# A change to a kernel

A Trainium2 kernel in raw Bass for eight cores. Each change is traced through the code before it is run; then its result is given, and at the end why.

## The inputs

From the reference program:

~~~python
kernel_name = 'mk_flamingo_gated_d2_seqx_r4_b06db5'
~~~

The reference program's inputs, by name, type and shape, before any split over the cores:

~~~text
x: float32 [16, 128, 256]
ctx_1024: float32 [16, 128, 256]
g_xattn: float32 [2]
g_ffn: float32 [2]
L0_xattn_W_Q: float32 [256, 1024]
L0_xattn_W_K: float32 [256, 1024]
L0_xattn_W_V: float32 [256, 1024]
L0_xattn_W_O: float32 [1024, 256]
L0_ffn_gate_w: float32 [32, 256]
L0_ffn_gate_up_w: float32 [32, 256, 256]
L0_ffn_down_w: float32 [32, 256, 128]
L1_xattn_Wq: float32 [256, 256]
L1_xattn_bq: float32 [256]
L1_xattn_Wk: float32 [256, 256]
L1_xattn_bk: float32 [256]
L1_xattn_Wv: float32 [256, 256]
L1_xattn_bv: float32 [256]
L1_ffn_router_w: float32 [4, 256]
L1_ffn_rn_g: float32 [256]
L1_ffn_rn_b: float32 [256]
L1_ffn_w1: float32 [4, 256, 512]
L1_ffn_ln_g: float32 [4, 512]
L1_ffn_ln_b: float32 [4, 512]
L1_ffn_w2: float32 [4, 512, 256]
L1_ffn_on_g: float32 [256]
L1_ffn_on_b: float32 [256]
~~~

## The kernel

This version passes the check below. Parts that the changes do not touch are left out, as marked.

~~~python
import itertools
from contextlib import ExitStack
import concourse.bass as bass
from concourse import mybir
F32 = mybir.dt.float32
F32R = mybir.dt.float32r
ALU = mybir.AluOpType
ACT = mybir.ActivationFunctionType
AX_X = mybir.AxisListType.X
CORES = 8
P = 128
D = 256
KC = D // P
SEQS, SEQ = 16, 128
TILES = SEQS // CORES
TOK = TILES * SEQ
HEADS, DH = 16, 64
HD = HEADS * DH
CH = HD // P
UH = 8
UNITS = TILES * HEADS // UH
UC = UH // 2
EXPERTS, TOPK, XD = 32, 8, 128
UP = KC * 2 * XD
EW = UP + D
PAIRS = EXPERTS // 2
RAW_SLOTS = 3
SPLIT_SLOTS = 8
WK_PARTS, WQ_PARTS = ((0, 1), (1, 2), (2, 4), (4, 6), (6, 8)), ((0, 2), (2, 4), (4, 6), (6, 8))
WQ_POOL = 2
H_SLOTS = 3
# ... lines 32 to 38 stand in the diff
EPS_LN = 1e-5
EPS_GATE = 1e-8
PASSES = ((0, 0), (0, 1), (1, 0))
UNITS_H = [(0, 0), (1, 0), (0, 1), (1, 1)] + [(e, t) for e in range(2, E1) for t in range(TILES)]
UNIT_NO = {unit: i for i, unit in enumerate(UNITS_H)}
NORMS = ([("A", 2)] + [(f"{n}{t}", 1) for n in "BC" for t in range(TILES)] + [("H00", 1), ("H10", 1), ("R", 2)]
         + [(f"H{e}{t}", 1) for e, t in UNITS_H[2:]] + [(f"O{t}", 1) for t in range(TILES)])
NORM_NO = {name: n for n, (name, _) in enumerate(NORMS)}
COLUMNS = [norm for norm in NORMS if norm[0] != "R"] + [("R", 2)]
NORM_AT = {name: sum(k for _, k in COLUMNS[:n]) for n, (name, _) in enumerate(COLUMNS)}
NORM_TILES = sum(k for _, k in NORMS)
NARROW = ("g", "gate", "router", "bq", "bk", "rn_g", "rn_b", "ln_g", "ln_b")
SMALL = {"g": 4, "gate": KC * EXPERTS, "router": KC * E1, "bq": KC, "bk": KC, "rn_g": KC, "rn_b": KC,
         "ln_g": E1 * HC1, "ln_b": E1 * HC1, "bv": D, "on_g": D, "on_b": D}
RING_JOBS = ([f"K{i}" for i in range(CH // 2)] + [f"Q{i}" for i in range(CH // 2)] + [f"V{n}" for n in range(4)]
             + ["CK", "LG"]
             + ["XC0", "CP0", "XC1", "XD0", "CP1", "XD1"]
             + [f"Z{e}{h}" for e in range(E1) for h in range(2)])
def program(nc, dram):
    with ExitStack() as stack:
# ... lines 59 to 67 left out
        def sems(names):
            return [stack.enter_context(nc.semaphore(n)) for n in names.split()]
# ... lines 70 to 88 left out
        gate = sb("gate", [P, KC, 2, EXPERTS], F32R)
        rscaled, rsums = sb("rscaled", [P, KC, 2, E1]), sb("rsums", [P, E1])
        rg = sb("rg", [P, KC, 2, E1], F32R)
        blogits, rlogits = sb("blogits", [P, TILES, EXPERTS]), sb("rlogits", [P, TILES, E1])
        sb("spare_line", [P, 8])
        dlogits = sb("dlogits", [P, TILES, E1])
# ... lines 95 to 107 left out
        ve, rstd, shift = (sb(n, [P, NORM_TILES]) for n in ("ve", "rstd", "shift"))
# ... lines 109 to 111 left out
        blog, brest, share = (sb(n, [P, TILES, EXPERTS]) for n in ("blog", "brest", "share"))
        below, above = (sb(n, [P, TILES, EXPERTS]) for n in ("below", "above"))
# ... lines 114 to 118 left out
        dw = sb("dw", [P, TILES, E1])
# ... lines 120 to 138 left out
        with ExitStack() as d:
            wd_raw = {n: sb(f"{n}_raw", [P, E1, KC * H1], F32, d) for n in ("w1", "w2")}
            w1 = pair("w1", [P, E1, KC * H1], d)
            z = sb("z", [P, 2, TILES, H1], F32, d)
            a32 = sb("a32", [P, 4, 2, TOK], F32, d)
            oacc, xb, oz, out = (sb(n, [P, TILES, D], F32, d) for n in ("oacc", "xb", "oz", "outs"))
# ... lines 145 to 161 left out
        with ExitStack() as c:
            w2 = pair("w2", [P, E1, HC1 * D], c)
            half_line(c)
            xdT = pair("xdT", [P, KC, TOK], c)
            ax = pair("ax", [P, 4, 2, TOK], c)
# ... lines 167 to 171 left out
        py = [bank(f"py{n}") for n in range(2)]
        x_in, wo_in, ak_in, av_in, aq_in, small_in, rows_in, w1_in, w2_in, out_done = sems(
            "x_in wo_in ak_in av_in aq_in small_in rows_in w1_in w2_in out_done")
        ctx_in, wv_in = sems("ctx_in0 ctx_in1"), sems("wv_in0 wv_in1")
        wk_in, wq_in = (sems(" ".join(f"{n}_in{c}" for c, _ in parts)) for n, parts in (("wk", WK_PARTS), ("wq", WQ_PARTS)))
        moe_in = sems(" ".join(f"moe_in{n}" for n in range(RAW_SLOTS)))
        const_done, tg_done, job_done, warm_done = sems("const_done tg_done job_done warm_done")
        st_done, mv_done, ve_done, rstd_done, shift_done, xn_done = sems("st_done mv_done ve_done rstd_done shift_done xn_done")
        ctx_hi, ctx_lo, xa_turned, xa_hi, wv_high, wv_split, wo_high, wo_split, c_hi, c_lo = sems(
            "ctx_high ctx_split xa_turned xa_hi wv_high wv_split wo_high wo_split c_high c_split")
        o_hi = sems("o_hi0 o_hi1 o_hi2 o_hi3")
        wq_high, wq_split = (sems(" ".join(f"{n}{c}" for c, _ in WQ_PARTS)) for n in ("wq_high", "wq_split"))
        kq_out, xa_out, s_done, neg_done, exp_done, rinv_done, vs_done, pv_done, o_out, o_done, xa_upd = sems(
            "kq_out xa_out s_done neg_done exp_done rinv_done vs_done pv_done o_out o_done xa_upd")
        xb_turned, xb_hi, xb_lo, gate_hi, gate_lo, blog_done, bsilu_done, b_step, share_done = sems(
            "xb_turned xb_hi xb_lo gate_hi gate_lo blog_done bsilu_done b_step share_done")
        whi_done, wlo_done, g_done, u_done, silu_done, h32_done, hhi_done, hlo_done, down_done = sems(
            "whi_done wlo_done g_done u_done silu_done h32_done hhi_done hlo_done down_done")
        y_done = sems("y_done0 y_done1")
        ckm_out, cv_done, cv_out, bq_done, xc_out, cs_done, cneg_done, cexp_done, cinv_done, cm_done, bv_done, cp_out, cu_done, xc_upd = sems(
            "ckm_out cv_done cv_out bq_done xc_out cs_done cneg_done cexp_done cinv_done cm_done bv_done cp_out cu_done xc_upd")
        ast_done, amv_done, aq_centred, vst_done, vmv_done, cv_centred, xc_centred, cscaled_done, cmean_done, bq_keys, bqk_out, dst_done, dmv_done, eps_done = sems(
# ... lines 194 to 201 stand in the diff
        taken = {f"K{i}": (kq_out, i + 1) for i in range(CH // 2)} | {f"Q{i}": (kq_out, CH // 2 + i + 1) for i in range(CH // 2)}
        taken |= {f"V{n}": (vs_done, n + 1) for n in range(4)}
        taken |= {"CK": (ckm_out, KC), "LG": (blog_done, 1)}
        for t in range(TILES):
            taken |= {f"XC{t}": (xc_out, t + 1), f"CP{t}": (cp_out, t + 1),
                      f"XD{t}": (xd_lo, t + 1)}
        taken |= {f"Z{e}{h}": (a32_done, 4 * e + 2 * h + 2) for e in range(E1) for h in range(2)}
        def bank_of(name):
            return ring[(job_no[name] + 1) % 2]
        def done_value(name):
            return job_no[name] + 1
        def at_tile(t):
            return slice(t * P, t * P + P)
        def attended_bank(u):
            return sc[0] if u == UNITS - 1 else py[0]
        def second_bank(e, t):
            return sc[0][:, 0:D] if (e, t) == (E1 - 1, 1) else py[e % 2][:, t * D:t * D + D]
# ... lines 219 to 222 left out
        def down_bank(e, t):
            return (*py, *ring)[(e + t * (e == EXPERTS - 1)) % 4][:, t * D:t * D + D]
# ... lines 225 to 229 left out
        def _(sp):
            for name, parts, sem in (("wk", WK_PARTS, wk_in), ("wq", WQ_PARTS, wq_in)):
                for n, ((c0, c1), landed) in enumerate(zip(parts, sem)):
                    sp.dma_start(w[name][:, c0:c1, :, :], dram[f"{name}{n}"]).then_inc(landed, 16)
                    if name == "wk" and c1 == 4:
                        sp.dma_start(x[:, :, :], dram["x"]).then_inc(x_in, 16)
            narrow = sum(SMALL[n] for n in NARROW)
            sp.dma_start(small[:, 0:narrow], dram["narrow"]).then_inc(small_in, 16)
            for half in range(2):
                sp.dma_start(w["wv"][:, :, half * 512:half * 512 + 512], dram[f"wv{half}"]).then_inc(wv_in[half], 16)
            sp.dma_start(wo[:, :, :], dram["wo"]).then_inc(wo_in, 16)
            sp.dma_start(cw["ak"][:, :, :], dram["ak"]).then_inc(ak_in, 16)
            sp.dma_start(cw["av"][:, :, :], dram["av"]).then_inc(av_in, 16)
            sp.dma_start(aq[:, :, :], dram["aq"]).then_inc(aq_in, 16)
            sp.dma_start(small[:, narrow:], dram["rows"]).then_inc(rows_in, 16)
            for p in range(PAIRS):
                if p >= RAW_SLOTS:
                    sp.wait_ge(wlo_done, 2 * (p - RAW_SLOTS) + 2)
                sp.dma_start(moe_raw[:, p % RAW_SLOTS, :, :], dram["moe"][p, :, :, :]).then_inc(moe_in[p % RAW_SLOTS], 16)
                if p == RAW_SLOTS + 3:
                    sp.wait_ge(o_done, TILES)
                if p in W1_AFTER:
                    e = W1_AFTER.index(p)
                    sp.dma_start(wd_raw["w1"][:, e, :], dram["w1"][e, :, :]).then_inc(w1_in, 16)
# ... lines 254 to 260 stand in the diff
        def _(pool):
            pool.memset(ones[:, :], 1.0).then_inc(const_done, 1)
            pool.memset(ident[:, :], 0.0).then_inc(const_done, 1)
            pool.memset(neghalf[:, :], -0.5).then_inc(const_done, 1)
            pool.memset(minus_one[:, :], -1.0).then_inc(const_done, 1)
            pool.memset(eps_ln[:, :], EPS_LN).then_inc(const_done, 1)
            pool.wait_ge(const_done, 5)
            pool.affine_select(out=ident[:, :], in_=ident[:, :], compare_op=ALU.not_equal, fill=1.0, base=0,
                               pattern=[[-1, P]], channel_multiplier=1).then_inc(const_done, 1)
            def rsqrt(name):
                pool.wait_ge(ve_done, NORM_NO[name] + 1)
                n, k = NORM_AT[name], dict(NORMS)[name]
                pool.tensor_tensor(rstd[:, n:n + k], ve[:, n:n + k], neghalf[:, 0:k], ALU.pow).then_inc(rstd_done, 1)
# ... lines 274 to 284 left out
            for n, (c0, c1) in enumerate(WQ_PARTS[:WQ_POOL]):
# ... lines 286 to 297 left out
            for n, name in enumerate(("ak", "av")):
# ... lines 299 to 301 left out
            for t in range(TILES):
                weights_lo(2 * t)
                weights_lo(2 * t + 1)
                rsqrt(f"B{t}")
                pool.wait_ge(xn_done, NORM_AT[f"B{t}"] + 1)
            for e in range(2 * TILES, EXPERTS):
                weights_lo(e)
            for e in range(E1):
                dense_lo(e)
            def second_lo(e, quarter=None):
                pool.wait_ge(w2_hi, e + 1)
                n = HC1 * D // 4
                at = slice(None) if quarter is None else slice(quarter * n, quarter * n + n)
# ... lines 315 to 329 stand in the diff
                act.dma_start(ctxT[:, k, :], dram[f"ctxT{k}"]).then_inc(ctx_in[k], 16)
            def weights_hi(e):
                act.wait_ge(moe_in[e // 2 % RAW_SLOTS], 16 * (e // 2 // RAW_SLOTS + 1))
                if e >= SPLIT_SLOTS:
                    act.wait_ge(down_done, TILES * (e - SPLIT_SLOTS + 1))
                act.activation(moe[0][:, e % SPLIT_SLOTS, :], moe_raw[:, e // 2 % RAW_SLOTS, e % 2, :], ACT.Copy).then_inc(whi_done, 1)
            def exps(u, halves=range(2)):
                b, c0 = unit(u)
                act.wait_ge(neg_done, u + 1)
                for j in halves:
                    for c in range(UC):
                        ins = act.activation(probs[:, b, 2 * (c0 + c) + j, :], sc[2 * (u % 2) + j][:, at_tile(c)], ACT.Exp,
                                             bias=neg[:, u, c, j:j + 1], accum_out=sums[:, u, c, j:j + 1])
                if 1 in halves:
                    ins.then_inc(exp_done, 1)
            def keys_out(i):
                act.wait_ge(job_done, done_value(f"K{i}"))
                act.activation(kT[:, 2 * i:2 * i + 2, :], bank_of(f"K{i}")[:, :].rearrange("p (c n) -> p c n", c=2), ACT.Copy
                               ).then_inc(kq_out, 1)
            def queries_out(i):
                act.wait_ge(job_done, done_value(f"Q{i}"))
                act.activation(qT[:, 2 * i:2 * i + 2, :], bank_of(f"Q{i}")[:, :].rearrange("p (c n) -> p c n", c=2), ACT.Copy,
                               scale=DH ** -0.5).then_inc(kq_out, 1)
            def query_weights_hi(n):
                c0, c1 = WQ_PARTS[n]
                act.wait_ge(wq_in[n], 16)
                act.activation(wq[0][:, c0:c1, :, :], w["wq"][:, c0:c1, :, :], ACT.Copy).then_inc(wq_high[n], 1)
            def attended_hi(u):
                b, c0 = unit(u)
                act.wait_ge(pv_done, u + 1)
                act.activation(oT_parts[0][:, c0:c0 + UC, at_tile(b)], attended_bank(u)[:, :].rearrange("p (c n) -> p c n", c=UC),
                               ACT.Copy).then_inc(o_hi[u], 1)
            def c_weights_hi(parts, name, landed):
                act.wait_ge(landed, 16)
                act.activation(parts[0][:, :, :], cw[name][:, :, :], ACT.Copy).then_inc(c_hi, 1)
# ... lines 365 to 369 left out
            act.activation(xaT[0][:, :, :], sc[0][:, :].rearrange("p (k n) -> p k n", k=KC), ACT.Copy).then_inc(xa_hi, 1)
# ... lines 371 to 379 left out
            act.activation(gate[:, :, 0, :], gate_raw, ACT.Copy).then_inc(gate_hi, 1)
# ... lines 381 to 397 left out
            act.activation(vec["bv"], vec["bv"], ACT.Copy, scale=tg[:, 1:2]).then_inc(bv_done, 1)
            weights_hi(4)
            def x_b_hi(t):
                act.wait_ge(xb_turned, t + 1)
                act.activation(xbT[0][:, :, at_tile(t)], py[0][:, t * D:t * D + D].rearrange("p (k n) -> p k n", k=KC),
                               ACT.Copy).then_inc(xb_hi, 1)
# ... lines 404 to 413 left out
            act.activation(cmT[:, :, :], sc[3][:, :].rearrange("p (c n) -> p c n", c=KC), ACT.Copy, scale=D ** -0.5).then_inc(ckm_out, 1)
            def x_hi(name, dst, t, sem):
                act.wait_ge(job_done, done_value(name))
                act.activation(dst[0][:, :, at_tile(t)], bank_of(name)[:, 0:D].rearrange("p (k n) -> p k n", k=KC),
                               ACT.Copy).then_inc(sem, 1)
            for e in range(EXPERTS):
# ... lines 420 to 423 left out
                if e == 0:
# ... lines 425 to 427 left out
                    act.activation(above[:, :, :], blog[:, :, :], ACT.Silu, scale=minus_one[:, 0:1]).then_inc(bsilu_done, 1)
                if e == 1:
                    weights_hi(SPLIT_SLOTS - 1)
                if e >= 2 and e + SPLIT_SLOTS - 2 < EXPERTS:
                    weights_hi(e + SPLIT_SLOTS - 2)
                act.wait_ge(h32_done, e + 1)
                if e >= H_SLOTS:
                    act.wait_ge(down_done, TILES * (e - H_SLOTS + 1))
                act.activation(hx[0][:, e % H_SLOTS, :], h_bank(e), ACT.Copy).then_inc(hhi_done, 1)
                if 0 <= e - DENSE_FROM < E1:
                    n = e - DENSE_FROM
                    act.wait_ge(w1_in, 16 * E1)
                    act.activation(w1[0][:, n, :], wd_raw["w1"][:, n, :], ACT.Copy).then_inc(wd_hi, 1)
                if 0 <= e - SECOND_FROM < E1:
                    n = e - SECOND_FROM
                    act.wait_ge(w2_in, 16 * E1)
                    act.wait_ge(wlo_done, EXPERTS)
                    act.activation(w2[0][:, n, :], wd_raw["w2"][:, n, :], ACT.Copy).then_inc(w2_hi, 1)
            act.activation(warm[:, 1:2], neghalf[:, 0:1], ACT.Exp).then_inc(warm_done, 1)
            def x_c(t):
                act.wait_ge(job_done, done_value(f"XC{t}"))
                act.activation(xcT[:, :, at_tile(t)], bank_of(f"XC{t}")[:, 0:D].rearrange("p (k n) -> p k n", k=KC),
                               ACT.Copy).then_inc(xc_out, 1)
# ... lines 451 to 454 left out
            def c_turned(t):
                act.wait_ge(job_done, done_value(f"CP{t}"))
                act.activation(cpT[:, t, :], bank_of(f"CP{t}")[:, 0:P], ACT.Copy).then_inc(cp_out, 1)
            def fold(n):
                act.activation(vec[n], vec[n], ACT.Copy, scale=tg[:, 3:4]).then_inc(fold_done, 1)
            act.wait_ge(bq_keys, TILES)
            act.activation(bqk[:, :, :], sc[0][:, P:3 * P].rearrange("p (t n) -> p t n", t=TILES), ACT.Copy).then_inc(bqk_out, 1)
# ... lines 462 to 471 left out
            def normalise(i):
                e, t = UNITS_H[i]
                at = NORM_AT[f"H{e}{t}"]
                act.wait_ge(shift_done, i + 1)
                if e >= 2:
                    act.wait_ge(job_done, done_value(f"Z{e - 2}1"))
                act.activation(z[:, e % 2, t, :], hidden_bank(i)[:, :], ACT.Identity, scale=rstd[:, at:at + 1],
                               bias=shift[:, at:at + 1]).then_inc(z_done, 1)
            def relu(e):
                for h in range(2):
                    name, n = f"Z{e}{h}", 2 * e + h
                    act.wait_ge(job_done, done_value(name))
                    if n >= 4:
                        act.wait_ge(ax_lo, n - 3)
                    for c in range(2):
# ... lines 487 to 492 stand in the diff
            act.activation(dex[:, :, 0:E1], dlog[:, :, 0:E1], ACT.Exp).then_inc(dex_done, 1)
            relu(0)
            relu(1)
            normalise(4)
            normalise(5)
            relu(2)
            normalise(6)
            normalise(7)
            relu(3)
            def last_root(t):
                n = NORM_AT[f"O{t}"]
# ... lines 504 to 511 stand in the diff
                n, k = NORM_AT[name], dict(NORMS)[name]
                for t in range(k):
                    if ready is not None:
                        dve.wait_ge(*ready(t))
                    dve.bn_stats(stats[:, n + t, :], src(t)).then_inc(st_done, 1)
            def reduced(name, eps=EPS_LN):
                n, k = NORM_AT[name], dict(NORMS)[name]
                for t in range(k):
                    dve.wait_ge(st_done, n + t + 1)
                    dve.bn_aggr(mv[:, n + t, :], stats[:, n + t, :]).then_inc(mv_done, 1)
                dve.wait_ge(mv_done, n + k)
                dve.tensor_scalar(ve[:, n:n + k], mv[:, n:n + k, 1], eps, None, ALU.add).then_inc(ve_done, 1)
# ... lines 524 to 526 left out
            def normed(name, dst, src, sem):
                dve.wait_ge(rstd_done, NORM_NO[name] + 1)
                for t in range(dict(NORMS)[name]):
                    n = NORM_AT[name] + t
                    dve.tensor_scalar(dst(t), src(t), mv[:, n, 0:1], rstd[:, n:n + 1], ALU.subtract, ALU.mult).then_inc(sem, 1)
# ... lines 532 to 548 left out
            for n, (c0, c1) in enumerate(WQ_PARTS):
# ... lines 550 to 557 left out
            def small_weights():
                dve.wait_ge(small_in, 16)
                for n, by in enumerate(("rn_g", "rn_b")):
                    dve.tensor_tensor(rscaled[:, :, n, :], router, vec[by].unsqueeze(2).broadcast_to([P, KC, E1]), ALU.mult
                                      ).then_inc(rscaled_done, 1)
                dve.tensor_scalar(bq_wide[:, :, :], vec["bq"].unsqueeze(2).broadcast_to([P, KC, P]), D ** -0.5, None, ALU.mult
# ... lines 564 to 579 left out
            def scale_values(u):
# ... lines 581 to 586 left out
                dve.tensor_tensor(vs[:, b, at].rearrange("p (h n) -> p h n", h=UH), bank_of(f"V{u}")[:, :].rearrange("p (h n) -> p h n", h=UH),
                                  rinv[:, u, :, :].rearrange("p c j -> p (c j)").unsqueeze(2).broadcast_to([P, UH, DH]),
                                  ALU.mult).then_inc(vs_done, 1)
# ... lines 590 to 595 left out
            def add_attention(b):
                dve.wait_ge(o_done, b + 1)
                dve.scalar_tensor_tensor(x[:, b, :], py[1][:, b * D:b * D + D], tg[:, 0:1], x[:, b, :],
                                         ALU.mult, ALU.add).then_inc(xa_upd, 1)
# ... lines 600 to 602 left out
            def x_b_lo(t):
                x_lo("XB", py[0][:, t * D:t * D + D].rearrange("p (k n) -> p k n", k=KC), t, xb_hi, xb_lo, xbT)
# ... lines 605 to 620 left out
                dve.wait_ge(ast_done, k + 1)
                dve.bn_aggr(amv[:, k, :], astats[:, k, :]).then_inc(amv_done, 1)
            attended_out(1)
            scale_values(2)
            dve.wait_ge(amv_done, KC)
            for k in range(KC):
                dve.tensor_scalar(aq[:, k, :], aq[:, k, :], amv[:, k, 0:1], None, ALU.subtract).then_inc(aq_centred, 1)
            scale_values(3)
            dve.wait_ge(tg_done, 1)
            add_attention(0)
            attended_out(2)
            x_b(0)
            attended_out(3)
# ... lines 634 to 639 stand in the diff
                                     vec["bv"].unsqueeze(1).broadcast_to([P, TILES, D]), ALU.mult, ALU.add).then_inc(cv_out, 1)
# ... lines 641 to 647 stand in the diff
                    dve.bn_aggr(vmv[:, t, :], vstats[:, t, :]).then_inc(vmv_done, 1)
            def values_centred(t):
                dve.wait_ge(vmv_done, TILES)
                dve.tensor_scalar(cv[:, t, 0:D], cv[:, t, 0:D], vmv[:, t, 0:1], None, ALU.subtract).then_inc(cv_centred, 1)
            def values_mean_column():
                dve.tensor_copy(cv[:, :, D:D + 1], vmv[:, :, 0:1]).then_inc(cv_centred, 1)
            steps = [0]
            def step(ins, sem=b_step):
                steps[0] += 1
                ins.then_inc(sem, 1)
                dve.wait_ge(sem, steps[0])
            def over(a, n):
                return a[:, :].unsqueeze(2).broadcast_to([P, TILES, n])
            def routing():
                dve.wait_ge(job_done, done_value("LG"))
                halves_of = bank_of("LG")[:, 0:2 * TILES * EXPERTS].rearrange("p (t h e) -> p t e h", h=2, e=EXPERTS)
                step(dve.tensor_reduce(blogits[:, :, :], halves_of, AX_X, ALU.add))
                step(dve.tensor_reduce(bneg[:, :], blogits[:, :, :], AX_X, ALU.max, negate=True))
                dve.scalar_tensor_tensor(blog[:, :, :], blogits[:, :, :], -1.0, over(bneg, EXPERTS), ALU.add, ALU.add).then_inc(blog_done, 1)
            def largest():
                dve.wait_ge(bsilu_done, 2)
                step(dve.reciprocal(above[:, :, :], above[:, :, :]))
                step(dve.scalar_tensor_tensor(bex, below[:, :, :], -1.0, above[:, :, :], ALU.mult, ALU.mult))
# ... lines 671 to 676 left out
            def over_sum():
                step(dve.tensor_reduce(btotal[:, :], btop[:, :, :], AX_X, ALU.add))
                step(dve.reciprocal(binv[:, :], btotal[:, :]))
            def shares():
                step(dve.scalar_tensor_tensor(chosen, brest[:, :, :], 0.0, bex, ALU.is_lt, ALU.mult))
                dve.scalar_tensor_tensor(share[:, :, :], chosen, tg[:, 2:3], over(binv, EXPERTS), ALU.mult, ALU.mult).then_inc(share_done, 1)
                dve.wait_ge(share_done, 1)
            def add_expert(e, t):
                dve.wait_ge(down_done, TILES * e + (t + 1 if e == EXPERTS - 1 else TILES))
                if e:
                    dve.wait_ge(y_done[t], e)
                dve.scalar_tensor_tensor(x[:, t, :], down_bank(e, t), share[:, t, e:e + 1], x[:, t, :],
                                         ALU.mult, ALU.add).then_inc(y_done[t], 1)
            routing()
            for e in range(EXPERTS):
# ... lines 692 to 695 left out
                dve.tensor_tensor(h_bank(e), silu[:, e % 2, :], sc[2 + e % 2][:, 0:TOK], ALU.mult).then_inc(h32_done, 1)
# ... lines 697 to 714 left out
            def measured_c(t):
                measured(f"C{t}", lambda _: x[:, t, :], lambda _: (y_done[t], EXPERTS))
            def centred_c(t):
                dve.tensor_scalar(xn[:, t, :], x[:, t, :], mv[:, NORM_AT[f"C{t}"], 0:1], None, ALU.subtract).then_inc(xc_centred, 1)
            def scores_c(t):
                n = NORM_AT[f"C{t}"]
                dve.wait_ge(cs_done, t + 1)
                dve.wait_ge(rstd_done, NORM_NO[f"C{t}"] + 1)
                dve.wait_ge(bqk_out, 1)
                dve.scalar_tensor_tensor(sc[t][:, 3 * P:4 * P], sc[t][:, 0:P], rstd[:, n:n + 1], bqk[:, t, :],
                                         ALU.mult, ALU.add).then_inc(cscaled_done, 1)
                dve.wait_ge(cscaled_done, t + 1)
                dve.tensor_reduce(cneg[:, t:t + 1], sc[t][:, 3 * P:4 * P], AX_X, ALU.max, negate=True).then_inc(cneg_done, 1)
            def over_sum_c(t):
                dve.wait_ge(cexp_done, t + 1)
                dve.reciprocal(cinv[:, t:t + 1], csums[:, t:t + 1]).then_inc(cinv_done, 1)
            def add_c(t):
                dve.wait_ge(cinv_done, t + 1)
                dve.wait_ge(xc_centred, t + 1)
                dve.wait_ge(cu_done, t + 1)
                dve.scalar_tensor_tensor(xn[:, t, :], py[t][:, 0:D], cinv[:, t:t + 1], xn[:, t, :],
                                         ALU.mult, ALU.add).then_inc(xc_upd, 1)
            def mean_c(t):
                dve.scalar_tensor_tensor(cmean[:, t:t + 1], py[t][:, D:D + 1], cinv[:, t:t + 1], mv[:, NORM_AT[f"C{t}"], 0:1],
                                         ALU.mult, ALU.add).then_inc(cmean_done, 1)
            def moments_d(t):
# ... lines 741 to 745 left out
                dve.tensor_scalar(eps_h[:, t:t + 1], dmv[:, t, 1:2], EPS_LN, EPS_LN, ALU.add, ALU.mult).then_inc(eps_done, 1)
            def x_d_lo(t):
                x_lo(f"XD{t}", halves(f"XD{t}"), t, xd_hi, xd_lo, xdT)
            def hidden_measured(i):
                e, t = UNITS_H[i]
                measured(f"H{e}{t}", lambda _: hidden_bank(i)[:, :], lambda _: (hid_done, i + 1))
# ... lines 752 to 755 left out
            def hidden_shift(i):
                e, t = UNITS_H[i]
                n = NORM_AT[f"H{e}{t}"]
                dve.wait_ge(rstd_done, NORM_NO[f"H{e}{t}"] + 1)
                dve.scalar_tensor_tensor(shift[:, n:n + 1], mv[:, n, 0:1], -1.0, rstd[:, n:n + 1], ALU.mult, ALU.mult
                                         ).then_inc(shift_done, 1)
            r = NORM_AT["R"]
            def router_scale():
                dve.wait_ge(eps_done, TILES)
                for t in range(TILES):
                    ins = dve.tensor_scalar(ve[:, r + t:r + t + 1], dmv[:, t, 1:2], eps_h[:, t:t + 1], None, ALU.add)
                ins.then_inc(ve_done, 1)
            add_expert(EXPERTS - 2, 0)
            add_expert(EXPERTS - 1, 0)
# ... lines 770 to 796 stand in the diff
            hidden_reduced(1)
            router_scale()
            hidden_measured(2)
            hidden_shift(1)
            hidden_reduced(2)
            hidden_measured(3)
            hidden_shift(2)
            hidden_reduced(3)
            dve.wait_ge(rstd_done, NORM_NO["R"] + 1)
            dve.wait_ge(logits_done, 1)
            dve.tensor_reduce(rlogits[:, :, :], py[1][:, 0:2 * TILES * E1].rearrange("p (t h e) -> p t e h", h=2, e=E1), AX_X, ALU.add
                              ).then_inc(rlogits_done, 1)
            dve.wait_ge(rlogits_done, 1)
            dve.wait_ge(rsum_done, 1)
            for t in range(TILES):
                dve.scalar_tensor_tensor(dlogits[:, t, :], rlogits[:, t, :], rstd[:, r + t:r + t + 1],
                                         rsums[:, :], ALU.mult, ALU.add).then_inc(dlogits_done, 1)
# ... lines 814 to 817 left out
            dve.tensor_tensor(dlog[:, :, 0:E1], dlogits[:, :, :], over(dneg, E1), ALU.add).then_inc(dlog_done, 1)
            dve.wait_ge(fold_done, 2)
            dve.wait_ge(cmean_done, TILES)
            for t in range(TILES):
                dve.scalar_tensor_tensor(xb[:, t, :], xn[:, t, :], cmean[:, t:t + 1], vec["on_b"], ALU.add, ALU.add).then_inc(xb_done, 1)
# ... lines 823 to 830 left out
            step(dve.tensor_reduce(dz[:, :], dex[:, :, 0:E1], AX_X, ALU.add), d_step)
            step(dve.tensor_reduce(dtop2[:, :], dtop[:, :, 0:2], AX_X, ALU.add), d_step)
            step(dve.scalar_tensor_tensor(dden[:, :], dz[:, :], EPS_GATE, dtop2[:, :], ALU.mult, ALU.add), d_step)
            step(dve.reciprocal(dinv[:, :], dden[:, :]), d_step)
            step(dve.scalar_tensor_tensor(dw[:, :, :], drest[:, :, 0:E1], 0.0, dex[:, :, 0:E1], ALU.is_lt, ALU.mult), d_step)
            step(dve.tensor_tensor(dw[:, :, :], dw[:, :, :], over(dinv, E1), ALU.mult), d_step)
            def add_second(e, tiles=range(TILES)):
                for t in tiles:
                    dve.wait_ge(second_done, 2 * e + (t + 1 if e == E1 - 1 else 2))
                    if e:
                        dve.wait_ge(oacc_done, TILES * (e - 1) + t + 1)
                    y = second_bank(e, t)
                    if e == 0:
                        ins = dve.tensor_scalar(oacc[:, t, :], y, dw[:, t, e:e + 1], None, ALU.mult)
                    else:
                        ins = dve.scalar_tensor_tensor(oacc[:, t, :], y, dw[:, t, e:e + 1], oacc[:, t, :], ALU.mult, ALU.add)
                    ins.then_inc(oacc_done, 1)
# ... lines 848 to 858 stand in the diff
            hidden_measured(5)
            hidden_shift(4)
            hidden_reduced(5)
            hidden_split(0)
            hidden_shift(5)
            hidden_split(1)
            hidden_measured(6)
            hidden_reduced(6)
            hidden_measured(7)
            hidden_shift(6)
            hidden_reduced(7)
            add_second(0)
            hidden_shift(7)
            hidden_split(2)
            add_second(1)
            hidden_split(3)
            add_second(2)
            def last_moments(t):
                add_second(E1 - 1, (t,))
                measured(f"O{t}", lambda _: oacc[:, t, :], lambda _: (oacc_done, TILES * (E1 - 1) + t + 1))
                n = NORM_AT[f"O{t}"]
                dve.wait_ge(st_done, n + 1)
                dve.bn_aggr(mv[:, n, :], stats[:, n, :]).then_inc(mv_done, 1)
                dve.wait_ge(mv_done, n + 1)
            def centred(t):
# ... lines 884 to 902 stand in the diff
            def turn(name):
                n = job_no[name]
                if n >= 2:
                    pe.wait_ge(*taken[RING_JOBS[n - 2]])
                return bank_of(name)
            def product32(out, stationary, moving, chunks):
                for k in range(chunks):
                    ins = pe.matmul(out, stationary(k), moving(k), start=k == 0, stop=k == chunks - 1)
                return ins
            def product(out, stationary, moving, chunks):
                for k in range(chunks):
                    for n, (p, q) in enumerate(PASSES):
# ... lines 915 to 994 left out
            def outs(b, half):
# ... lines 996 to 999 left out
                for c in range(half * UC, half * UC + UC):
                    for n, (p, q) in enumerate(PASSES):
# ... lines 1002 to 1005 left out
            def x_b(t):
                pe.wait_ge(xn_done, NORM_AT[f"B{t}"] + 1)
# ... lines 1008 to 1040 left out
            def router_logits(t):
# ... lines 1042 to 1045 left out
                ins = both_halves(bank_of("LG")[:, 2 * t * EXPERTS:2 * (t + 1) * EXPERTS], lambda p, k: xbT[p][:, k, at_tile(t)], gate, EXPERTS)
# ... lines 1047 to 1073 left out
            def first_gate():
                pe.wait_ge(wlo_done, 1)
                pe.wait_ge(xb_hi, TILES)
                for n, (p, q) in enumerate(((0, 0), (1, 0), (0, 1))):
# ... lines 1078 to 1083 left out
            def down(e):
                s = e % SPLIT_SLOTS
                pe.wait_ge(hlo_done, e + 1)
                if e >= 4:
                    for done in y_done:
# ... lines 1089 to 1093 left out
                for t in range(TILES):
                    if e == EXPERTS - 1 and t:
                        for done in y_done:
                            pe.wait_ge(done, e - 2)
                    product(down_bank(e, t), lambda p, _: hx[p][:, e % H_SLOTS, at_tile(t)],
                            lambda q, _: moe[q][:, s, UP:EW], 1).then_inc(down_done, 1)
            for e in range(EXPERTS):
                gate_up(e)
                if 2 <= e < EXPERTS - 1:
                    down(e - 2)
                if e >= EXPERTS - 2:
                    down(e - 1)
            pe.wait_ge(bq_done, 1)
            pe.wait_ge(silu_done, EXPERTS - 1)
            for t in range(TILES):
                product32(sc[0][:, (t + 1) * P:(t + 2) * P], lambda k: bq_wide[:, k, :], lambda k: ckT[:, k, at_tile(t)], KC).then_inc(bq_keys, 1)
            down(EXPERTS - 1)
            def x_c(t):
                pe.wait_ge(y_done[t], EXPERTS)
                transposed(f"XC{t}", x, t)
            def c_scores(t):
                pe.wait_ge(ckm_out, KC + 1)
                pe.wait_ge(xc_out, t + 1)
                product32(sc[t][:, 0:P], lambda k: xcT[:, k, at_tile(t)], lambda k: cmT[:, k, at_tile(t)], KC).then_inc(cs_done, 1)
            def c_turned(t):
                out = turn(f"CP{t}")
                pe.wait_ge(cexp_done, t + 1)
                pe.transpose(out[:, 0:P], cp[:, t, :], ident[:, :]).then_inc(job_done, 1)
            def c_values(t):
                pe.wait_ge(cp_out, t + 1)
                pe.wait_ge(cv_centred, TILES + 1)
                pe.matmul(py[t][:, 0:D + 1], cpT[:, t, :], cv[:, t, 0:D + 1], start=True, stop=True).then_inc(cu_done, 1)
            def x_d(t):
                pe.wait_ge(xc_upd, t + 1)
                transposed(f"XD{t}", xn, t)
            keep_warm(1)
            x_c(0)
            keep_warm(2)
            c_scores(0)
            pe.wait_ge(rscaled_done, 2)
            product32(sc[2][:, TOK:TOK + E1], lambda k: ones[:, :], lambda k: rscaled[:, k, 1, :], KC).then_inc(rsums_done, 1)
            keep_warm(4)
# ... lines 1136 to 1142 left out
            def hidden_part(i, k):
                e, t = UNITS_H[i]
                if k == 0:
# ... lines 1146 to 1149 left out
                    if i >= 4:
                        pe.wait_ge(z_done, i - 3)
                for n, (p, q) in enumerate(PASSES):
                    ins = pe.matmul(hidden_bank(i)[:, :], xdT[p][:, k, at_tile(t)], w1[q][:, e, k * H1:k * H1 + H1],
                                    start=k == 0 and n == 0, stop=k == KC - 1 and n == 2)
                if k == KC - 1:
                    ins.then_inc(hid_done, 1)
            def hidden(i):
                for k in range(KC):
                    hidden_part(i, k)
            def turned(e):
                for h in range(2):
                    out = turn(f"Z{e}{h}")
                    for t in range(TILES):
                        pe.wait_ge(z_done, UNIT_NO[e, t] + 1)
                        for c in range(2):
                            at = (2 * h + c) * P
                            ins = pe.transpose(out[:, c * TOK + t * P:c * TOK + t * P + P], z[:, e % 2, t, at:at + P], ident[:, :])
                    ins.then_inc(job_done, 1)
            def second(e):
                if e >= 2:
                    pe.wait_ge(oacc_done, TILES * (e - 1))
                if e == 1:
                    pe.wait_ge(dlogits_done, TILES)
                for c in range(HC1):
                    n = 2 * e + c // 2
# ... lines 1176 to 1182 stand in the diff
                                            start=c == 0 and t == 0 and k == 0, stop=c == HC1 - 1 and k == len(PASSES) - 1,
                                            skip_group_check=True)
                    if c % 2:
                        ins.then_inc(second_done, 1)
# ... lines 1187 to 1193 stand in the diff
                        pe.wait_ge(ax_lo, n + 1)
                        for k, (p, q) in enumerate(PASSES):
                            ins = pe.matmul(second_bank(e, t), ax[p][:, n % 4, c % 2, at_tile(t)], w2[q][:, e, c * D:c * D + D],
                                            start=c == 0 and k == 0, stop=c == HC1 - 1 and k == len(PASSES) - 1)
                    ins.then_inc(second_done, 1)
            hidden_part(0, 0)
            c_values(1)
            hidden_part(0, 1)
            x_d(1)
            for i in range(1, 2 * TILES):
                hidden(i)
            pe.wait_ge(rg_lo, 1)
            pe.wait_ge(cmean_done, TILES)
# ... lines 1207 to 1214 stand in the diff
            hidden(7)
            second(0)
            turned(2)
            second(1)
            turned(3)
            second(2)
            second_last()
def kernel(**inputs):
    import numpy as np
    import concourse.bacc as bacc
    from concourse.bass_utils import run_bass_kernel_spmd
    def rows(a):
        a = np.asarray(a)
# ... lines 1228 to 1232 left out
    for short, parts in (("wk", WK_PARTS), ("wq", WQ_PARTS)):
        chunks = every.pop(short).reshape(P, KC, CH, P).swapaxes(1, 2)
        every |= {f"{short}{n}": chunks[:, c0:c1] for n, (c0, c1) in enumerate(parts)}
# ... lines 1236 to 1245 left out
    every["w1"] = inputs["L1_ffn_w1"].reshape(E1, KC, P, H1).swapaxes(1, 2).reshape(E1, P, KC * H1)
    every["w2"] = inputs["L1_ffn_w2"].reshape(E1, HC1, P, D).swapaxes(1, 2).reshape(E1, P, HC1 * D)
    for short, name in (("bq", "xattn_bq"), ("bk", "xattn_bk"), ("rn_g", "ffn_rn_g"), ("rn_b", "ffn_rn_b")):
        small[short] = rows(inputs["L1_" + name])
    for short in ("ln_g", "ln_b"):
        small[short] = inputs["L1_ffn_" + short].reshape(E1, HC1, P).transpose(2, 0, 1).reshape(P, E1 * HC1)
# ... lines 1252 to 1259 left out
    for core in range(CORES):
# ... lines 1261 to 1270 left out
~~~

## The check

Each version is built for the chip and then run in the instruction-level simulator with its race detector on. The run must end, and the outputs must be finite and agree with the reference within bounds. A version can fail by a data race, a semaphore race, a deadlock, NaN or inf, wrong values, a read of memory that it has not written, or a refusal by the build. The simulator fills memory that was never written with NaN and refuses most reads of bytes that still belong to an earlier tile.

## Change 1, to the kernel above

~~~diff
--- before.py
+++ after.py
@@ -32,7 +32,8 @@
 XA_AT = CH - 4
 DENSE_FROM = 22
 SECOND_FROM = 27
-THIRD_AFTER = ("H00", "H01", "H11")
+HI_BY_ACT, HI_BY_DVE = (1, 3), (0, 2)
+SECOND_LO = (0, 3, 3, 3, 3, 1, 2)
 W1_AFTER = (6, 8, 10, 12)
 E1, H1 = 4, 512
 HC1 = H1 // P
@@ -194,8 +195,9 @@
             "ast_done amv_done aq_centred vst_done vmv_done cv_centred xc_centred cscaled_done cmean_done bq_keys bqk_out dst_done dmv_done eps_done")
         wd_hi, wd_lo, xd_hi, xd_lo, rscaled_done, rg_hi, rg_lo, rsums_done, rsum_done, logits_done, rlogits_done, dlogits_done, dlog_done, dex_done, d_step = sems(
             "wd_hi wd_lo xd_hi xd_lo rscaled_done rg_hi rg_lo rsums_done rsum_done logits_done rlogits_done dlogits_done dlog_done dex_done d_step")
-        w2_hi, w2_lo, ax_hi, ax_lo, hid_done, z_done, a32_done, second_done, oacc_done, fold_done, oz_done, xb_done, root_done, rroot_done, out_ready = sems(
-            "w2_high w2_split ax_high ax_split hid_done z_done a32_done second_done oacc_done fold_done oz_done xb_done root_done rroot_done out_ready")
+        w2_hi, w2_lo, ax_hi, ax_hi_act, ax_lo, hid_done, z_done, a32_done, second_done, oacc_done, fold_done, oz_done, xb_done, root_done, rroot_done, oscaled_done = sems(
+            "w2_high w2_split ax_high ax_high_act ax_split hid_done z_done a32_done second_done oacc_done fold_done oz_done xb_done root_done rroot_done oscaled_done")
+        out_ready = sems("out_ready0 out_ready1")
         job_no = {name: n for n, name in enumerate(RING_JOBS)}
         routed = ring[(job_no["LG"] + 1) % 2]
         bex, chosen = (routed[:, n * TILES * EXPERTS:(n + 1) * TILES * EXPERTS].rearrange("p (t e) -> p t e", e=EXPERTS) for n in (2, 3))
@@ -254,7 +256,7 @@
             for e in range(E1):
                 sp.dma_start(wd_raw["w2"][:, e, :], dram["w2"][e, :, :]).then_inc(w2_in, 16)
             for t in range(TILES):
-                sp.wait_ge(out_ready, t + 1)
+                sp.wait_ge(out_ready[t], 1)
                 sp.dma_start(dram["out"][:, t, :], out[:, t, :]).then_inc(out_done, 16)
             sp.wait_ge(out_done, 16 * TILES)
         @block.gpsimd
@@ -315,15 +317,21 @@
                 pool.tensor_tensor(w2[1][:, e, at], wd_raw["w2"][:, e, at], w2[0][:, e, at].bitcast(F32), ALU.subtract).then_inc(w2_lo, 1)
             pool.wait_ge(down_done, TILES * (EXPERTS - SPLIT_SLOTS + 3))
             second_lo(0)
+            pool.wait_ge(down_done, TILES * (EXPERTS - 3))
+            for quarter in range(2):
+                second_lo(3, quarter)
             for name, _ in NORMS[NORM_NO["C0"]:NORM_NO["O0"]]:
                 rsqrt(name)
+                if name == "C0":
+                    for quarter in range(2, 4):
+                        second_lo(3, quarter)
                 if name == "C1":
                     pool.wait_ge(xc_centred, TILES)
                     second_lo(1)
                     second_lo(2)
-                    second_lo(3, 0)
-                if name in THIRD_AFTER:
-                    second_lo(3, THIRD_AFTER.index(name) + 1)
+            pool.wait_ge(oscaled_done, 1)
+            pool.wait_ge(xb_done, 1)
+            pool.tensor_tensor(out[:, 0, :], out[:, 0, :], xb[:, 0, :], ALU.add).then_inc(out_ready[0], 1)
         @block.scalar
         def _(act):
             for k in range(KC):
@@ -487,6 +495,11 @@
                         k = e * HC1 + 2 * h + c
                         act.activation(a32[:, n % 4, c, :], bank_of(name)[:, c * TOK:c * TOK + TOK], ACT.Relu,
                                        scale=vec["ln_g"][:, k:k + 1], bias=vec["ln_b"][:, k:k + 1]).then_inc(a32_done, 1)
+                    if e in HI_BY_ACT:
+                        act.wait_ge(a32_done, 2 * n + 2)
+                        if n >= 4:
+                            act.wait_ge(second_done, n - 3)
+                        act.activation(ax[0][:, n % 4, :, :], a32[:, n % 4, :, :], ACT.Copy).then_inc(ax_hi_act, 1)
             for i in range(2 * TILES):
                 normalise(i)
             act.wait_ge(dlog_done, 1)
@@ -504,8 +517,12 @@
                 act.wait_ge(mv_done, n + 1)
                 act.activation(root[:, t:t + 1], mv[:, n, 1:2], ACT.Sqrt, bias=eps_ln[:, 0:1]).then_inc(root_done, 1)
             act.activation(warm[:, 1:2], ones[:, 0:1], ACT.Sqrt).then_inc(warm_done, 1)
-            for t in range(TILES):
-                last_root(t)
+            last_root(0)
+            act.wait_ge(oz_done, 1)
+            act.wait_ge(rroot_done, 1)
+            n = NORM_AT["O0"]
+            act.activation(out[:, 0, :], oz[:, 0, :], ACT.Copy, scale=rstd[:, n:n + 1]).then_inc(oscaled_done, 1)
+            last_root(1)
         @block.vector
         def _(dve):
             def measured(name, src, ready=None):
@@ -634,6 +651,7 @@
             x_b_lo(0)
             add_attention(1)
             x_b(1)
+            x_b_lo(1)
             dve.wait_ge(cv_done, 1)
             dve.wait_ge(bv_done, 1)
             dve.scalar_tensor_tensor(cv[:, :, 0:D], sc[1][:, :].rearrange("p (t n) -> p t n", t=TILES), tg[:, 1:2],
@@ -641,7 +659,6 @@
             dve.wait_ge(cv_out, 1)
             for t in range(TILES):
                 dve.bn_stats(vstats[:, t, :], cv[:, t, 0:D]).then_inc(vst_done, 1)
-            x_b_lo(1)
             def values_mean():
                 for t in range(TILES):
                     dve.wait_ge(vst_done, t + 1)
@@ -770,27 +787,27 @@
             measured_c(0)
             reduced("C0")
             add_expert(EXPERTS - 3, 1)
+            scores_c(0)
             add_expert(EXPERTS - 2, 1)
-            scores_c(0)
             add_expert(EXPERTS - 1, 1)
             measured_c(1)
             reduced("C1")
             centred_c(0)
+            over_sum_c(0)
+            add_c(0)
             centred_c(1)
-            over_sum_c(0)
+            scores_c(1)
             dve.wait_ge(rsums_done, 1)
             dve.tensor_copy(rsums[:, :], sc[2][:, TOK:TOK + E1]).then_inc(rsum_done, 1)
-            add_c(0)
-            scores_c(1)
             x_d_lo(0)
             moments_d(0)
             mean_c(0)
             over_sum_c(1)
             add_c(1)
             moments_d(1)
-            hidden_measured(0)
             mean_c(1)
             x_d_lo(1)
+            hidden_measured(0)
             hidden_reduced(0)
             hidden_measured(1)
             hidden_shift(0)
@@ -848,11 +865,14 @@
             def hidden_split(e):
                 for n in (2 * e, 2 * e + 1):
                     s = n % 4
-                    dve.wait_ge(a32_done, 2 * n + 2)
-                    if n >= 4:
-                        dve.wait_ge(second_done, n - 3)
-                    dve.tensor_copy(ax[0][:, s, :, :], a32[:, s, :, :]).then_inc(ax_hi, 1)
-                    dve.wait_ge(ax_hi, n + 1)
+                    if e in HI_BY_ACT:
+                        dve.wait_ge(ax_hi_act, 2 * HI_BY_ACT.index(e) + n % 2 + 1)
+                    else:
+                        dve.wait_ge(a32_done, 2 * n + 2)
+                        if n >= 4:
+                            dve.wait_ge(second_done, n - 3)
+                        dve.tensor_copy(ax[0][:, s, :, :], a32[:, s, :, :]).then_inc(ax_hi, 1)
+                        dve.wait_ge(ax_hi, 2 * HI_BY_DVE.index(e) + n % 2 + 1)
                     dve.tensor_tensor(ax[1][:, s, :, :], a32[:, s, :, :], ax[0][:, s, :, :].bitcast(F32), ALU.subtract).then_inc(ax_lo, 1)
             hidden_measured(4)
             hidden_reduced(4)
@@ -884,19 +904,22 @@
                 n = NORM_AT[f"O{t}"]
                 dve.scalar_tensor_tensor(oz[:, t, :], oacc[:, t, :], mv[:, n, 0:1], vec["on_g"],
                                          ALU.subtract, ALU.mult).then_inc(oz_done, 1)
-            def finished(t):
+            def inverse_root(t):
                 n = NORM_AT[f"O{t}"]
                 dve.wait_ge(root_done, t + 1)
                 dve.reciprocal(rstd[:, n:n + 1], root[:, t:t + 1]).then_inc(rroot_done, 1)
+            def finished(t):
+                n = NORM_AT[f"O{t}"]
                 dve.wait_ge(rroot_done, t + 1)
                 dve.wait_ge(oz_done, t + 1)
                 dve.wait_ge(xb_done, t + 1)
-                dve.scalar_tensor_tensor(out[:, t, :], oz[:, t, :], rstd[:, n:n + 1], xb[:, t, :], ALU.mult, ALU.add).then_inc(out_ready, 1)
+                dve.scalar_tensor_tensor(out[:, t, :], oz[:, t, :], rstd[:, n:n + 1], xb[:, t, :], ALU.mult, ALU.add).then_inc(out_ready[t], 1)
             last_moments(0)
             centred(0)
+            inverse_root(0)
             last_moments(1)
-            finished(0)
             centred(1)
+            inverse_root(1)
             finished(1)
         @block.tensor
         def _(pe):
@@ -1176,7 +1199,7 @@
                     if c % 2 == 0:
                         pe.wait_ge(ax_lo, n + 1)
                     if c == 0:
-                        pe.wait_ge(w2_lo, e + 1)
+                        pe.wait_ge(w2_lo, max(n + 1 for n, expert in enumerate(SECOND_LO) if expert == e))
                     for t in range(TILES):
                         for k, (p, q) in enumerate(PASSES):
                             ins = pe.matmul(second_bank(e, t), ax[p][:, n % 4, c % 2, at_tile(t)], w2[q][:, e, c * D:c * D + D],
@@ -1187,7 +1210,7 @@
             def second_last():
                 e = E1 - 1
                 pe.wait_ge(oacc_done, TILES * (e - 1))
-                pe.wait_ge(w2_lo, E1 + 3)
+                pe.wait_ge(w2_lo, len(SECOND_LO))
                 for t in range(TILES):
                     for c in range(HC1):
                         n = 2 * e + c // 2
@@ -1207,8 +1230,8 @@
             for t in range(TILES):
                 ins = both_halves(py[1][:, 2 * t * E1:2 * (t + 1) * E1], lambda p, k: xdT[p][:, k, at_tile(t)], rg, E1)
             ins.then_inc(logits_done, 1)
+            hidden(4)
             turned(0)
-            hidden(4)
             hidden(5)
             turned(1)
             hidden(6)
~~~

### Trace

1. Hunks in order.
 - Constants: `THIRD_AFTER` goes; `HI_BY_ACT`, `HI_BY_DVE` and `SECOND_LO` come.
 - Semaphores: `ax_hi_act` and `oscaled_done` are new; `out_ready` becomes two.
 - SP: waits `out_ready[t]` ≥ 1.
 - Pool: two quarters of `second_lo(3)` move ahead of the `rsqrt` loop, two follow `C0`; a closing add on `out[:, 0, :]` is new.
 - ACT: `relu` also writes `ax[0]` for experts 1 and 3; the tail scales `out[:, 0, :]`.
 - DVE: `x_b_lo(1)` moves up; `scores_c(0)` moves ahead of `add_expert(EXPERTS - 2, 1)`; the C and D steps are reordered.
 - DVE: `hidden_split` gets two branches; `finished` is split into `inverse_root` and `finished`.
 - PE: `w2_lo` thresholds change; `hidden(4)` goes ahead of `turned(0)`.

2. Semaphore counts of `w2_lo`. Pool issues experts 0, 3, 3, 3, 3, 1, 2, which is `SECOND_LO`. The maxima are 1 for e=0, 6 for e=1, 7 for e=2, and `second_last` waits 7, as E1 + 3 did. Each threshold comes after the bytes it stands for.

3. Can Pool's early `second_lo(3)` deadlock or hit live weights? It waits `down_done` 2*29 = 58 and `w2_hi` 4. ACT gives the fourth `w2_hi` at e = 30, after `h32_done` 31, `down_done` 56 and `wlo_done` 32, all Pool `weights_lo` work already issued. None needs `rsqrt("C0")`, so there is no cycle. The allocation lines that would place `w2[1]` against the `moe` slots are left out. The wait frees experts 0 to 28, leaving slots 5, 6 and 7. Nothing printed shows a conflict.

4. The ACT branch of `relu`. For e=1, n=2 and 3: `a32_done` 6 and 8, slots 2 and 3, first use. For e=3, n=6 waits `second_done` 3 and n=7 waits 4; slot 2 was read by the first half of `second(1)`, which gives increment 3. PE issues `second(1)` before `turned(3)`, so ACT is not blocked on later work. DVE waits `ax_hi_act` 1, 2 for n=2, 3 and 3, 4 for n=6, 7; `ax_hi` 1, 2 for n=0, 1 and 3, 4 for n=4, 5. DVE's `a32` read and `ax[1]` write follow through ACT's waits on `a32_done` and `second_done`. These counts agree.

5. The output tail. DVE `inverse_root(0)` waits `root_done` 1 from `last_root(0)`; ACT then waits `oz_done` 1 and `rroot_done` 1 and writes `out[:, 0, :]`. Pool waits `oscaled_done` 1 and `xb_done` 1 and adds in place, all SBUF and so legal for GpSimd. It increments `out_ready[0]`; DVE increments `out_ready[1]`. Each semaphore has one writer.

6. `hidden(4)` before `turned(0)`. `hidden_part` waits `z_done` i-3 = 1 for i=4; `turned(0)` needs `z_done` 1 and 3. `normalise(0..3)` depends on neither. The ring job order is unchanged. DVE `hidden_split(0)` waits `a32_done` 2 after `hidden_measured(5)`, and PE reaches `hidden(5)` after `turned(0)` without DVE's split. No cycle appears.

7. `scores_c(0)` now precedes `add_expert(30, 1)`. First, does it block? It waits `cs_done` 1. PE needs `down(31)` first, whose t=1 waits `y_done` ≥ 29, so expert 28 must be added for tile 1; the explicit DVE calls start tile 1 at expert 29, so expert 28 belongs to the loop before. `x_c(0)` needs `y_done[0]` 32, given by `add_expert(31, 0)`. No deadlock.

8. Second, what did the old order protect? `add_expert(30, 1)` reads `down_bank(30, 1)` = `(*py, *ring)[30 % 4]` = index 2 = `ring[0]`, columns 256:512. `add_expert(31, 1)` reads index (31+1) % 4 = 0, `py[0]`. Ring jobs: K 0-3, Q 4-7, V 8-11, CK 12, LG 13, XC0 14, CP0 15, XC1 16. `bank_of("CP0")` is `ring[(15 + 1) % 2]` = `ring[0]`, the same bank.

9. Which waits precede PE's CP0 write? `turn("CP0")` waits `taken["LG"]` = `blog_done` 1, long past. Then `pe.wait_ge(cexp_done, t + 1)` with value 1, then `pe.transpose(out[:, 0:P], cp[:, t, :], ident[:, :])`. ACT's exponential depends on `scores_c(0)` through `cneg_done`. Formerly `scores_c(0)` followed `add_expert(30, 1)` on DVE, and the result passed through DVE semaphores. Now `cneg_done` 1 is raised before `add_expert(30, 1)` is issued.

10. Could an earlier PE wait supply the order? Before CP0 in the printed code come `x_c(0)` (`y_done[0]` 32, tile 0 only), `c_scores(0)` and `rscaled_done`. `down(31)` covers `y_done[1]` only to 29, while expert 30's tile 1 read raises it to 31. `x_c(1)` waits `y_done[1]` 32, but XC1 is job 16 and `done_value` counts jobs in order, so CP0 is issued ahead of it. ACT cannot wait for XC1 before the exponential without a cycle. Lines 1136 to 1142 and 451 to 454 are left out; an extra wait there is not shown.

11. Do disjoint columns save it? CP0 writes columns 0:128 and DVE reads 256:512, all partitions. The Trainium skill, on PSUM, states that TensorE writing while VectorE reads one bank × quadrant collides even at disjoint columns, and must be guarded by bank. The passing `down` honours this: expert 31's tile 1 goes to another bank and waits on both `y_done` semaphores. ACT's `c_turned(0)` then reads `ring[0]` too, equally unordered with DVE's read.

12. Remaining DVE order. `add_c(0)` waits `cu_done` 1; `c_values(0)` needs `cp_out` 1 and `cv_centred`, not `centred_c(1)` or `rsum_done` as printed, and `xc_centred` 1 is met. `x_d_lo(1)` before `hidden_measured(0)` needs XD1, issued by PE after `hidden_part(0, 1)`; no cycle. For `x_b_lo(1)` the ACT lines around `x_b_hi(1)` are left out.

13. Weighing: the counts, the `ax[0]` handoff and the output tail close. The moved `scores_c(0)` removes the only printed order between DVE's read of `ring[0]` for expert 30 tile 1 and PE's transpose CP0 into `ring[0]`. It is a missing order on every schedule, though actual overlap depends on the exponential's length against the add. The forecast is a PSUM bank conflict reported as a data race.

Verdict before the run: it fails with a data race (chance of passing: 14 in 100).

### Result

The version failed with a data race.

~~~text
PsumBankConflict: PSUM bank conflict (core 0): PE WRITE(ring0) and the earlier DVE READ(ring0) both use PSUM bank 0, partitions 0-31, and nothing orders them: the earlier instruction is DVE instruction #214 and engine PE is only synchronized with DVE instructions through #213.
Prior Instruction I-1301 : DVE TensorScalarPtr wait:S[y_done1]>=30 out=[dt.float32@x_set+256:[[512, 128], [1, 256]]] in=[dt.float32@ring0_set+256:[[512, 128], [1, 256]], dt.float32@share_set+62:[[64, 128], [1, 1]], dt.float32@x_set+256:[[512, 128], [1, 256]]] op0=AluOpType.mult reverse0=False op1=AluOpType.add reverse1=False apply_transpose=False is_tensor_scalar_addr=False is_scalar_tensor_tensor=True is_tensor_tensor_scan=False negate_second_output=False  update:S[y_done1]++1
Current Instruction I-2643 :  PE Matmult wait:S[cexp_done]>=1 out=[dt.float32@ring0_set:[[512, 128], [1, 128]]] in=[dt.float32@ident_set:[[128, 128], [1, 128]], dt.float32@cp_set:[[256, 128], [1, 128]]] start_tensor_calc=True stop_tensor_calc=True is_transpose=True tile_size=(128, 128) tile_position=(0, 0)  update:S[job_done]++1
~~~

## Trying a fix

Steps 8 to 11 found it: DVE #214 is `add_expert(EXPERTS - 2, 1)`, reading `ring0` from column 256, and PE's CP0 transpose reaches DVE only through #213. PE needs `y_done[1]` at 31, expert 30's increment. Waiting in PE's `c_turned` keeps the early `scores_c(0)`.

~~~diff
--- before.py
+++ after.py
@@ -1141,4 +1141,5 @@
             def c_turned(t):
                 out = turn(f"CP{t}")
+                pe.wait_ge(y_done[1], EXPERTS - 1)
                 pe.wait_ge(cexp_done, t + 1)
                 pe.transpose(out[:, 0:P], cp[:, t, :], ident[:, :]).then_inc(job_done, 1)
~~~

Value 31 of `y_done[1]` is raised by the reading instruction, so the transpose and ACT's later copy both follow it. That add needs only `down_done` 62 and earlier adds, so no cycle arises; the increment to 32 follows the counted ones on DVE. CP1 finds the wait met. Remaining risk lies behind the first stop: reordered D steps, the Pool and ACT tail, and aliases whose allocation is left out. A pass is likely. Chance of passing: 82 in 100.

The patched version passed the check.

The pass confirms that the wait orders PE's CP0 transpose after the conflicting read, though the patched version was not run on a chip. It cures the fault and gives up the overlap of CP0 with that add. Moving `scores_c(0)` back would also mend it, at the cost of that move. The forecast's "needs only `down_done` 62 and earlier adds" leaves out `scores_c(0)`, which precedes the add on DVE and waits for `cs_done`, `rstd_done` and `bqk_out`; PE issues `c_scores(0)` before CP0, so no cycle follows.

## Why change 1 failed

The deciding rule is in the Trainium skill's page on PSUM: two engines in one bank × quadrant must be ordered, even at disjoint columns. Before the change the add stood ahead of `scores_c(0)` on DVE, so the chain through `cneg_done` and `cexp_done` covered it as well. The chip does not arbitrate, so overlap there can raise `PSUM_COLLISION` and spoil data. Whether the timings do overlap is not run.

The trace in hindsight. Steps 8 to 10 decided it, and they hold: the bank index of the add, the job number of CP0, and the late wait that comes from ahead of the add. Step 11 holds too in denying that disjoint columns help.

Step 10 rested in part on left-out lines (1136 to 1142, 451 to 454); the message settles that no order was hidden there. Steps 3 and 12 left open the `w2[1]` placement and the lines around `x_b_hi(1)`; the patched version keeps both moves and passes, so for the simulator they close. ACT's CP0 read, which step 11 also called unordered, follows the transpose and so is ordered by the same wait.

To carry over. When a change moves a consumer earlier on one engine, list the PSUM accesses that it now overtakes. Check that the next access by another engine to the same bank and quadrant is still ordered after each of them, by its own wait or through a chain of waits, even if the columns differ.
